# Pipeline granularity cut from two-slice slabs to single slices with four turn buffers, and first-batch start-up reordered (half-piece loads, setup moved later, separate distance table)

A Trainium2 kernel in raw Bass, reviewed for correctness before it was run.

## The reference

~~~python
import numpy as np
import jax
import jax.numpy as jnp
def _softmax(x, axis=-1):
    return jax.nn.softmax(x, axis=axis)
def _gelu(x):
    return jax.nn.gelu(x, approximate=True)
def _silu(x):
    return jax.nn.silu(x)
def _sigmoid(x):
    return jax.nn.sigmoid(x)
def _layernorm(x, axis=-1, eps=1e-05):
    m = jnp.mean(x, axis=axis, keepdims=True)
    v = jnp.var(x, axis=axis, keepdims=True)
    return (x - m) / jnp.sqrt(v + eps)
def _scatter_add(tgt, idx, src, axis=0):
    return tgt.at[idx].add(src)
def _segment_sum(src, seg, n):
    return jax.ops.segment_sum(src, seg, n)
kernel_name = 'mk_cond_resid_d2_seqx_r2_a4591e'
def setup_inputs(seed: int=0):
    np.random.seed(seed)
    _w = jnp.asarray
    def _rec_inputs():
        import jax
        import jax.numpy as jnp
        _rk = jax.random.key(seed)
        x = -7.109e-05 + 0.9999 * jax.random.normal(jax.random.fold_in(_rk, 1), (8, 512, 2048), jnp.float32)
        _lenS = 512 - jax.random.randint(jax.random.fold_in(_rk, 7), (8,), 0, max(1, 512 // 4) + 1, jnp.int32)
        _lenS2 = 512 - jax.random.randint(jax.random.fold_in(_rk, 8), (8,), 0, max(1, 512 // 4) + 1, jnp.int32)
        itok_B_0_15 = jax.random.randint(jax.random.fold_in(_rk, 11), (8,), 0, 16, jnp.int32)
        itok_B_9_3973 = jax.random.randint(jax.random.fold_in(_rk, 12), (8,), 9, 1987, jnp.int32)
        return (x, itok_B_0_15, itok_B_9_3973)
    x, itok_B_0_15, itok_B_9_3973 = _rec_inputs()
    def _L0_cond_setup():
        import jax, jax.numpy as jnp
        import numpy as np
        MAX_LORAS = 16
        IN, OUT = (2048, 2048)
        B, S = (8, 1024)
        key = jax.random.key(seed)
        k1, k2, k3 = jax.random.split(key, 3)
        x = jax.random.normal(k1, (B, S, IN), dtype=jnp.float32)
        adapter_ids = jax.random.randint(k2, (B,), 0, MAX_LORAS)
        weight = jax.random.normal(k3, (MAX_LORAS, OUT, IN), dtype=jnp.float32) * 0.02
        return {'x': x, 'adapter_ids': adapter_ids, 'weight': weight}
    _L0_cond_all = _L0_cond_setup()
    _L0_cond_in = {k: v for k, v in _L0_cond_all.items() if k in ('weight',)}
    del _L0_cond_all
    def _L1_cond_setup():
        import jax, jax.numpy as jnp
        import numpy as np
        from jax import lax
        B, E, T = (32, 256, 2048)
        K = 5
        PAD = (K - 1) // 2
        key = jax.random.key(seed)
        k1, k2, k3 = jax.random.split(key, 3)
        x = jax.random.normal(k1, (B, E, T), dtype=jnp.float32)
        length = jax.random.randint(k2, (B,), 1, T + 1, dtype=jnp.int64)
        conv_w = jax.random.normal(k3, (1, 1, K), dtype=jnp.float32) * (1.0 / np.sqrt(K))
        return {'x': x, 'length': length, 'conv_w': conv_w}
    _L1_cond_all = _L1_cond_setup()
    _L1_cond_in = {k: v for k, v in _L1_cond_all.items() if k in ('conv_w',)}
    del _L1_cond_all
    return {'x': x, 'itok_B_0_15': itok_B_0_15, 'itok_B_9_3973': itok_B_9_3973, 'L0_cond_weight': _L0_cond_in['weight'], 'L1_cond_conv_w': _L1_cond_in['conv_w']}
def reference(x, itok_B_0_15, itok_B_9_3973, L0_cond_weight, L1_cond_conv_w):
    import jax
    import jax.numpy as jnp
    def _L0_cond_ref(x, adapter_ids, weight):
        import jax, jax.numpy as jnp
        import numpy as np
        MAX_LORAS = 16
        IN, OUT = (2048, 2048)
        B, S = (8, 1024)
        w = weight[adapter_ids]
        return jnp.einsum('bsi,boi->bso', x, w)
    def _L1_cond_ref(x, length, conv_w):
        import jax, jax.numpy as jnp
        import numpy as np
        from jax import lax
        B, E, T = (32, 256, 2048)
        K = 5
        PAD = (K - 1) // 2
        mask = (jnp.arange(T)[None, :] < length[:, None]).astype(x.dtype)
        denom = length.astype(x.dtype)[:, None]
        y = jnp.einsum('bet,bt->be', x, mask) / denom
        yc = lax.conv_general_dilated(y[:, None, :], conv_w, window_strides=(1,), padding=[(PAD, PAD)], dimension_numbers=('NCH', 'OIH', 'NCH'))[:, 0, :]
        gate = jax.nn.sigmoid(yc)
        return x * gate[:, :, None]
    x = x + _L0_cond_ref(x, itok_B_0_15, L0_cond_weight)
    x = x + _L1_cond_ref(x, itok_B_9_3973, L1_cond_conv_w)
    return x
_drawn_inputs = setup_inputs
def setup_inputs(seed=0):
    import zlib
    import numpy as np
    out = dict(_drawn_inputs(seed))
    spreads = {}
    factors = {'L1_cond_conv_w': 4.09}
    for name, (base, spread) in spreads.items():
        noise = np.random.default_rng([zlib.crc32(name.encode()), seed]).standard_normal(out[name].shape)
        drawn = base * np.exp(spread * noise) if base else spread * noise
        out[name] = jnp.asarray(drawn.astype(out[name].dtype))
    for name, factor in factors.items():
        out[name] = (out[name] * factor).astype(out[name].dtype)
    return out
~~~

## The kernel before

This version passed the check below.

~~~python
from contextlib import ExitStack
import concourse.bass as bass
from concourse import mybir
ALU = mybir.AluOpType
ACT = mybir.ActivationFunctionType
AX_X = mybir.AxisListType.X
F32 = mybir.dt.float32
F32R = mybir.dt.float32r
BF16 = mybir.dt.bfloat16
I32 = mybir.dt.int32
P = 128
BLK = 32
QUADS = P // BLK
ROWS = 512
def lora_gate_program(nc, x, adapter_ids, lengths, weight, conv_w, out):
    B, S, D = x.shape
    ADAPTERS, OUT_DIM, _ = weight.shape
    TAPS = conv_w.shape[-1]
    PAD = (TAPS - 1) // 2
    assert S == ROWS and OUT_DIM == D and D % (QUADS * BLK) == 0
    CHUNKS = OUT_DIM // ROWS
    ST = S // P
    SLICES = D // P
    SLAB = 2
    SLABS = SLICES // SLAB
    PIECES = 2
    PSLABS = SLABS // PIECES
    PCOLS = D // QUADS // PIECES
    RB = ROWS // BLK
    SETS = 2
    OPERANDS = CHUNKS + 1
    LOAD_INC = 16 * QUADS
    x_v = x.rearrange("n (c b) (q g i) -> n q g b c i", b=BLK, q=QUADS, g=PIECES)
    w_v = weight.rearrange("a (m c b) (q g i) -> a m q g b c i", m=CHUNKS, b=BLK, q=QUADS, g=PIECES)
    res_v = x.rearrange("n (t p) (m j) -> n m p t j", p=P, m=CHUNKS)
    out_v = out.rearrange("n (t p) (m j) -> n m p t j", p=P, m=CHUNKS)
    with ExitStack() as ctx:
        def sb(name, shape, dt=F32):
            return ctx.enter_context(nc.sbuf_tensor(name, shape, dt))
        def sem(name):
            return ctx.enter_context(nc.semaphore(name))
        raw = [sb(f"raw{i}", [P, RB, PCOLS]) for i in range(2)]
        x_hi = sb("x_hi", [P, SLICES, ROWS], F32R)
        x_lo = sb("x_lo", [P, SLICES, ROWS], F32R)
        w_hi = sb("w_hi", [P, SLICES, ROWS], F32R)
        w_lo = sb("w_lo", [P, SLICES, ROWS], F32R)
        turned = [sb(f"turned{i}", [P, SLAB, ROWS]) for i in range(2)]
        x1 = sb("x1", [P, ST, D])
        column = sb("column", [P, ROWS])
        masked = [sb(f"masked{i}", [P, ROWS], BF16) for i in range(2)]
        band = sb("band", [P, 3, P])
        ids = sb("ids", [1, B], I32)
        len_i = sb("len_i", [P, B], I32)
        len_f = sb("len_f", [P, CHUNKS, B])
        len_inv = sb("len_inv", [P, B])
        taps = sb("taps", [P, TAPS])
        part = sb("part", [P, ST, CHUNKS])
        total = sb("total", [P, ST])
        mean = sb("mean", [P, ST + 2])
        gate = sb("gate", [P, ST])
        gate1 = sb("gate1", [P, ST])
        psum = ctx.enter_context(nc.psum_tensor("psum", [P, SETS, ST, ROWS], F32))
        consts_loaded = sem("consts_loaded")
        ids_loaded = sem("ids_loaded")
        raw_loaded = [sem(f"raw_loaded{i}") for i in range(2)]
        half_loaded = [sem(f"half_loaded{i}") for i in range(2)]
        raw_turned = [sem(f"raw_turned{i}") for i in range(2)]
        x_hi_ready = sem("x_hi_ready")
        w_hi_ready = sem("w_hi_ready")
        x_lo_ready = sem("x_lo_ready")
        w_lo_ready = sem("w_lo_ready")
        slab_used = sem("slab_used")
        sums_ready = sem("sums_ready")
        set_free = [sem(f"set_free{i}") for i in range(SETS)]
        residual_loaded = [sem(f"residual_loaded{m}") for m in range(CHUNKS)]
        added = sem("added")
        summed = sem("summed")
        total_ready = sem("total_ready")
        mean_ready = sem("mean_ready")
        conv_ready = sem("conv_ready")
        gate_read = sem("gate_read")
        gate_ready = sem("gate_ready")
        scaled = sem("scaled")
        stored = [sem(f"stored{m}") for m in range(CHUNKS)]
        iota_ready = sem("iota_ready")
        band_steps = sem("band_steps")
        setup_steps = sem("setup_steps")
        block = ctx.enter_context(nc.Block())
        def x_piece(g):
            return 2 * g
        def w_piece(m, g):
            return 2 * g + 1 if m == 0 else 2 * PIECES + (m - 1) * PIECES + g
        def before(b, n):
            return OPERANDS * PIECES // 2 * b + n // 2
        @block.sync
        def _(sp):
            sp.dma_start(ids[:, :], adapter_ids.rearrange("(a n) -> a n", a=1)).then_inc(ids_loaded, 16)
            def load(b, n, source, half=None, empty=False):
                if not empty:
                    sp.wait_ge(raw_turned[n % 2], PSLABS * before(b, n))
                cols = slice(0, PCOLS) if half is None else slice(half * PCOLS // 2, (half + 1) * PCOLS // 2)
                arrived = half_loaded if half == 0 else raw_loaded
                for q in range(QUADS):
                    sp.dma_start(raw[n % 2][BLK * q:BLK * (q + 1), :, cols],
                                 source(q)[:, :, :, cols].rearrange("n b c i -> (n b) c i")
                                 ).then_inc(arrived[n % 2], 16)
            def load_x(b, g, **how):
                load(b, x_piece(g), lambda q: x_v[bass.ds(b, 1), q, g], **how)
            def load_w(b, adapter, m, g, **how):
                load(b, w_piece(m, g), lambda q: w_v[bass.ds(adapter, 1), m, q, g], **how)
            def adapter_of(b):
                return sp.value_load(ids[0:1, bass.ds(b, 1)], min_val=0, max_val=ADAPTERS - 1)
            def chunks(b, adapter, ms):
                for m in ms:
                    for g in range(PIECES):
                        load_w(b, adapter, m, g)
            def start_batch(b, first=False):
                if first:
                    load_x(b, 0, half=0, empty=True)
                    sp.wait_ge(ids_loaded, 16)
                    adapter = adapter_of(b)
                    load_w(b, adapter, 0, 0, half=0, empty=True)
                    load_x(b, 0, half=1, empty=True)
                    load_w(b, adapter, 0, 0, half=1, empty=True)
                else:
                    adapter = adapter_of(b)
                for g in range(first, PIECES):
                    load_x(b, g)
                    load_w(b, adapter, 0, g)
                chunks(b, adapter, [1])
                for m in range(CHUNKS):
                    if not first:
                        sp.wait_ge(stored[m], b * 16)
                    sp.dma_start(x1[:, :, m * ROWS:(m + 1) * ROWS],
                                 res_v[bass.ds(b, 1), m].rearrange("n p t j -> (n p) t j")
                                 ).then_inc(residual_loaded[m], 16)
            start_batch(0, first=True)
            with sp.Fori(0, B - 1) as b:
                chunks(b, adapter_of(b), range(2, CHUNKS))
                start_batch(b + 1)
            chunks(B - 1, adapter_of(B - 1), range(2, CHUNKS))
            for m in range(CHUNKS):
                sp.wait_ge(stored[m], B * 16)
        def slab(t, k):
            return t[:, k * SLAB:(k + 1) * SLAB, :]
        @block.vector
        def _(dve):
            step = [0]
            def chain(ins, s=setup_steps):
                step[0] += 1
                ins.then_inc(s, 1)
                dve.wait_ge(s, step[0])
            dve.wait_ge(consts_loaded, 32)
            chain(nc.vector.memset(mean[:, :], 0.0))
            chain(nc.vector.tensor_copy(len_f[:, 0, :], len_i[:, :]))
            chain(nc.vector.reciprocal(len_inv[:, :], len_f[:, 0, :]))
            for m in range(1, CHUNKS):
                chain(nc.vector.tensor_scalar(len_f[:, m, :], len_f[:, 0, :], -float(m * ROWS), None, ALU.add))
            dve.wait_ge(iota_ready, 2)
            distance = turned[0][:, 0, 0:3 * P].rearrange("p (n m) -> p n m", n=3)
            term = turned[1][:, 0, 0:3 * P].rearrange("p (n m) -> p n m", n=3)
            chain(nc.vector.tensor_scalar(band[:, :, :], distance, 0.0, taps[:, 0:1], ALU.is_equal, ALU.mult))
            for j in range(1, TAPS):
                chain(nc.vector.tensor_scalar(term, distance, float(j), taps[:, j:j + 1], ALU.is_equal, ALU.mult))
                chain(nc.vector.tensor_tensor(band[:, :, :], band[:, :, :], term, ALU.add))
            def turn(b, n, t, to, halved=False):
                src = raw[n % 2][:, :, t * SLAB * BLK:(t + 1) * SLAB * BLK]
                if halved and t < PSLABS // 2:
                    dve.wait_ge(half_loaded[n % 2], LOAD_INC)
                else:
                    dve.wait_ge(raw_loaded[n % 2], LOAD_INC * (before(b, n) + 1))
                nc.vector.transpose(to[:, :, :].rearrange("p j (c b) -> p j c b", b=BLK),
                                    src.rearrange("p c (j a) -> p j c a", a=BLK)).then_inc(raw_turned[n % 2], 1)
            def turn_chunk(b, m):
                for k in range(SLABS):
                    done = (b * CHUNKS + m) * SLABS + k
                    dve.wait_ge(slab_used, done - SLABS + 1)
                    dve.wait_ge(w_lo_ready, done - 1)
                    if m == 1 and k == 0:
                        dve.wait_ge(x_lo_ready, (b + 1) * SLABS)
                    turn(b, w_piece(m, k // PSLABS), k % PSLABS, turned[k % 2])
            def turn_first(b, first=False):
                for k in range(SLABS):
                    done = b * CHUNKS * SLABS + k
                    if not first:
                        dve.wait_ge(slab_used, done - SLABS + 1)
                        if k == 0:
                            dve.wait_ge(w_lo_ready, done - 1)
                    if k > 0:
                        dve.wait_ge(x_lo_ready, b * SLABS + k)
                    turn(b, x_piece(k // PSLABS), k % PSLABS, turned[0], first and k < PSLABS)
                    if not first or k > 0:
                        dve.wait_ge(w_lo_ready, done)
                    turn(b, w_piece(0, k // PSLABS), k % PSLABS, turned[1], first and k < PSLABS)
                    dve.wait_ge(x_hi_ready, b * SLABS + k + 1)
                    nc.vector.tensor_tensor(slab(x_lo, k), turned[0][:, :, :], slab(x_hi, k).bitcast(F32),
                                            ALU.subtract).then_inc(x_lo_ready, 1)
            def finish_chunk(b, m):
                n = b * CHUNKS + m
                cols = slice(m * ROWS, (m + 1) * ROWS)
                dve.wait_ge(residual_loaded[m], (b + 1) * 16)
                for t in range(ST + 1):
                    if t < ST:
                        if t < ST - 1:
                            dve.wait_ge(sums_ready, n * (ST - 1) + t + 1)
                        else:
                            dve.wait_ge(slab_used, (n + 1) * SLABS)
                        nc.vector.tensor_tensor(x1[:, t, cols], psum[:, m % SETS, t, :], x1[:, t, cols],
                                                ALU.add).then_inc(set_free[m % SETS], 1)
                    if t > 0:
                        dve.wait_ge(set_free[m % SETS], (b * (CHUNKS // SETS) + m // SETS) * ST + t)
                        if t > 2:
                            dve.wait_ge(summed, n * ST + t - 2)
                        nc.vector.scalar_tensor_tensor(
                            out=masked[t % 2][:, :], in0=column[:, :], scalar=len_f[:, m, bass.ds(b, 1)],
                            in1=x1[:, t - 1, cols], op0=ALU.is_lt, op1=ALU.mult,
                            accum_out=part[:, t - 1, m:m + 1]).then_inc(summed, 1)
            def row_means(b):
                dve.wait_ge(summed, (b + 1) * CHUNKS * ST)
                nc.vector.tensor_reduce(total[:, :], part[:, :, :], AX_X, ALU.add).then_inc(total_ready, 1)
                dve.wait_ge(total_ready, b + 1)
                nc.vector.tensor_scalar(mean[:, 1:ST + 1], total[:, :], len_inv[:, bass.ds(b, 1)], None,
                                        ALU.mult).then_inc(mean_ready, 1)
            def batch_chunks(b):
                for m in range(1, CHUNKS):
                    turn_chunk(b, m)
                    finish_chunk(b, m - 1)
            turn_first(0, first=True)
            with dve.Fori(0, B - 1) as b:
                batch_chunks(b)
                turn_first(b + 1)
                finish_chunk(b, CHUNKS - 1)
                row_means(b)
            batch_chunks(B - 1)
            finish_chunk(B - 1, CHUNKS - 1)
            row_means(B - 1)
        @block.scalar
        def _(act):
            act.dma_start(len_i[:, :], lengths.rearrange("(a n) -> a n", a=1).to_broadcast([P, B])
                          ).then_inc(consts_loaded, 16)
            act.dma_start(taps[:, :], conv_w.rearrange("a b k -> (a b) k").to_broadcast([P, TAPS])
                          ).then_inc(consts_loaded, 16)
            def round_slab(b, n, t, hi, full, ready):
                act.wait_ge(raw_turned[n % 2], PSLABS * before(b, n) + t + 1)
                nc.scalar.copy(hi, full[:, :, :]).then_inc(ready, 1)
            def round_chunk(b, m):
                for k in range(SLABS):
                    round_slab(b, w_piece(m, k // PSLABS), k % PSLABS, slab(w_hi, k), turned[k % 2], w_hi_ready)
            def round_first(b):
                for k in range(SLABS):
                    round_slab(b, x_piece(k // PSLABS), k % PSLABS, slab(x_hi, k), turned[0], x_hi_ready)
                    round_slab(b, w_piece(0, k // PSLABS), k % PSLABS, slab(w_hi, k), turned[1], w_hi_ready)
            def store(b, m):
                act.wait_ge(scaled, b * CHUNKS + m + 1)
                act.dma_start(out_v[bass.ds(b, 1), m].rearrange("n p t j -> (n p) t j"),
                              x1[:, :, m * ROWS:(m + 1) * ROWS]).then_inc(stored[m], 16)
            def gate_and_store(b):
                act.wait_ge(conv_ready, b + 1)
                nc.scalar.activation(gate[:, :], psum[:, 1, 0, 0:ST], ACT.Sigmoid).then_inc(gate_read, 1)
                act.wait_ge(gate_read, b + 1)
                nc.scalar.add(gate1[:, :], gate[:, :], 1.0).then_inc(gate_ready, 1)
                act.wait_ge(gate_ready, b + 1)
                for m in range(CHUNKS):
                    cols = slice(m * ROWS, (m + 1) * ROWS)
                    for t in range(ST):
                        last = nc.scalar.mul(x1[:, t, cols], x1[:, t, cols], gate1[:, t:t + 1])
                    last.then_inc(scaled, 1)
                    if m > 0:
                        store(b, m - 1)
                store(b, CHUNKS - 1)
            round_first(0)
            with act.Fori(0, B - 1) as b:
                for m in range(1, CHUNKS):
                    round_chunk(b, m)
                round_first(b + 1)
                gate_and_store(b)
            for m in range(1, CHUNKS):
                round_chunk(B - 1, m)
            gate_and_store(B - 1)
        @block.gpsimd
        def _(pool):
            for n, shift in enumerate((0, -P, P)):
                last = nc.gpsimd.iota(turned[0][:, 0, n * P:(n + 1) * P], pattern=[[-1, P]], base=shift + PAD,
                                      channel_multiplier=1, allow_small_or_imprecise_dtypes=True)
            last.then_inc(iota_ready, 1)
            nc.gpsimd.iota(column[:, :], pattern=[[1, ROWS]], base=0, channel_multiplier=0,
                           allow_small_or_imprecise_dtypes=True).then_inc(iota_ready, 1)
            def split_chunk(b, m):
                for k in range(SLABS):
                    pool.wait_ge(w_hi_ready, (b * CHUNKS + m) * SLABS + k + 1)
                    full = turned[1 if m == 0 else k % 2]
                    nc.gpsimd.tensor_tensor(slab(w_lo, k), full[:, :, :], slab(w_hi, k).bitcast(F32),
                                            ALU.subtract).then_inc(w_lo_ready, 1)
            with pool.Fori(0, B) as b:
                for m in range(CHUNKS):
                    split_chunk(b, m)
        @block.tensor
        def _(pe):
            def multiply_slab(b, m, k):
                pe.wait_ge(w_lo_ready, (b * CHUNKS + m) * SLABS + k + 1)
                if m == 0:
                    pe.wait_ge(x_lo_ready, b * SLABS + k + 1)
                for t in range(ST):
                    for s in range(k * SLAB, (k + 1) * SLAB):
                        acc = psum[:, m % SETS, t, :]
                        rows = slice(t * P, (t + 1) * P)
                        last_slice = s == SLICES - 1
                        nc.tensor.matmul(acc, x_hi[:, s, rows], w_hi[:, s, :], start=(s == 0), stop=False)
                        nc.tensor.matmul(acc, x_hi[:, s, rows], w_lo[:, s, :], start=False, stop=False)
                        mm = nc.tensor.matmul(acc, x_lo[:, s, rows], w_hi[:, s, :], start=False, stop=last_slice)
                        if last_slice and t < ST - 1:
                            mm.then_inc(sums_ready, 1)
                mm.then_inc(slab_used, 1)
            def convolve(b):
                acc = psum[:, 1, 0, 0:ST]
                pe.wait_ge(mean_ready, b + 1)
                nc.tensor.matmul(acc, band[:, 0, :], mean[:, 1:ST + 1], start=True, stop=False)
                nc.tensor.matmul(acc, band[:, 1, :], mean[:, 0:ST], start=False, stop=False)
                nc.tensor.matmul(acc, band[:, 2, :], mean[:, 2:ST + 2], start=False, stop=True).then_inc(conv_ready, 1)
            def chunk(b, m, first=False, conv_of=None):
                if not first:
                    pe.wait_ge(set_free[m % SETS], (b * (CHUNKS // SETS) + m // SETS) * ST)
                    if m == 1:
                        pe.wait_ge(gate_ready, b)
                for k in range(SLABS):
                    multiply_slab(b, m, k)
                    if conv_of is not None and k == SLABS // 2:
                        convolve(conv_of)
            for m in range(SETS):
                chunk(0, m, first=True)
            with pe.Fori(0, B - 1) as b:
                for m in range(SETS, CHUNKS):
                    chunk(b, m)
                chunk(b + 1, 0, conv_of=b)
                chunk(b + 1, 1)
            for m in range(SETS, CHUNKS):
                chunk(B - 1, m)
            convolve(B - 1)
def kernel(x, itok_B_0_15, itok_B_9_3973, L0_cond_weight, L1_cond_conv_w):
    import numpy as np
    import concourse.bacc as bacc
    from concourse.bass_utils import run_bass_kernel_spmd
    arrays = {
        "x": np.ascontiguousarray(x),
        "adapter_ids": np.ascontiguousarray(itok_B_0_15),
        "lengths": np.ascontiguousarray(itok_B_9_3973),
        "weight": np.ascontiguousarray(L0_cond_weight),
        "conv_w": np.ascontiguousarray(L1_cond_conv_w),
    }
    nc = bacc.Bacc("TRN2", target_bir_lowering=False, num_devices=1)
    aps = {name: nc.dram_tensor(name, a.shape, mybir.dt.from_np(a.dtype), kind="ExternalInput").ap()
           for name, a in arrays.items()}
    out = nc.dram_tensor("out", arrays["x"].shape, F32, kind="ExternalOutput").ap()
    lora_gate_program(nc, aps["x"], aps["adapter_ids"], aps["lengths"], aps["weight"], aps["conv_w"], out)
    r = run_bass_kernel_spmd(nc, [arrays], core_ids=[0])
    return r.results[0]["out"]
~~~

## The change

The turn, round, split and multiply pipeline now works on one 128-row contraction slice at a time instead of a slab of two, with four small `turned` buffers in place of two large ones. Matrix work can then start after a smaller amount of preparation, and engines hand over more finely. All four pieces that the first batch needs for its first chunk arrive in halves. The length and band setup on the vector engine moves behind the first batch's turns, with a dedicated `distance` table and the `masked` scratch serving as temporary space.

~~~diff
--- before.py
+++ after.py
@@ -20,13 +20,12 @@
     assert S == ROWS and OUT_DIM == D and D % (QUADS * BLK) == 0
     CHUNKS = OUT_DIM // ROWS
     ST = S // P
     SLICES = D // P
-    SLAB = 2
-    SLABS = SLICES // SLAB
     PIECES = 2
-    PSLABS = SLABS // PIECES
+    PSLICES = SLICES // PIECES
     PCOLS = D // QUADS // PIECES
+    TURNED = 4
     RB = ROWS // BLK
     SETS = 2
     OPERANDS = CHUNKS + 1
     LOAD_INC = 16 * QUADS
@@ -43,12 +42,13 @@
         x_hi = sb("x_hi", [P, SLICES, ROWS], F32R)
         x_lo = sb("x_lo", [P, SLICES, ROWS], F32R)
         w_hi = sb("w_hi", [P, SLICES, ROWS], F32R)
         w_lo = sb("w_lo", [P, SLICES, ROWS], F32R)
-        turned = [sb(f"turned{i}", [P, SLAB, ROWS]) for i in range(2)]
+        turned = [sb(f"turned{i}", [P, ROWS]) for i in range(TURNED)]
         x1 = sb("x1", [P, ST, D])
         column = sb("column", [P, ROWS])
-        masked = [sb(f"masked{i}", [P, ROWS], BF16) for i in range(2)]
+        masked = sb("masked", [P, 2, ROWS], BF16)
+        distance = sb("distance", [P, 3, P])
         band = sb("band", [P, 3, P])
         ids = sb("ids", [1, B], I32)
         len_i = sb("len_i", [P, B], I32)
         len_f = sb("len_f", [P, CHUNKS, B])
@@ -68,9 +68,9 @@
         x_hi_ready = sem("x_hi_ready")
         w_hi_ready = sem("w_hi_ready")
         x_lo_ready = sem("x_lo_ready")
         w_lo_ready = sem("w_lo_ready")
-        slab_used = sem("slab_used")
+        slice_used = sem("slice_used")
         sums_ready = sem("sums_ready")
         set_free = [sem(f"set_free{i}") for i in range(SETS)]
         residual_loaded = [sem(f"residual_loaded{m}") for m in range(CHUNKS)]
         added = sem("added")
@@ -94,108 +94,121 @@
             return OPERANDS * PIECES // 2 * b + n // 2
         @block.sync
         def _(sp):
             sp.dma_start(ids[:, :], adapter_ids.rearrange("(a n) -> a n", a=1)).then_inc(ids_loaded, 16)
-            def load(b, n, source, half=None, empty=False):
-                if not empty:
-                    sp.wait_ge(raw_turned[n % 2], PSLABS * before(b, n))
-                cols = slice(0, PCOLS) if half is None else slice(half * PCOLS // 2, (half + 1) * PCOLS // 2)
-                arrived = half_loaded if half == 0 else raw_loaded
+            def load(b, n, source):
+                sp.wait_ge(raw_turned[n % 2], PSLICES * before(b, n))
+                for q in range(QUADS):
+                    sp.dma_start(raw[n % 2][BLK * q:BLK * (q + 1)],
+                                 source(q).rearrange("n b c i -> (n b) c i")).then_inc(raw_loaded[n % 2], 16)
+            def load_half(n, half, source):
+                if n >= 2:
+                    sp.wait_ge(raw_turned[n % 2], PSLICES * (before(0, n) - 1) + PSLICES // 2 * (half + 1))
+                cols = slice(half * PCOLS // 2, (half + 1) * PCOLS // 2)
                 for q in range(QUADS):
                     sp.dma_start(raw[n % 2][BLK * q:BLK * (q + 1), :, cols],
                                  source(q)[:, :, :, cols].rearrange("n b c i -> (n b) c i")
-                                 ).then_inc(arrived[n % 2], 16)
-            def load_x(b, g, **how):
-                load(b, x_piece(g), lambda q: x_v[bass.ds(b, 1), q, g], **how)
-            def load_w(b, adapter, m, g, **how):
-                load(b, w_piece(m, g), lambda q: w_v[bass.ds(adapter, 1), m, q, g], **how)
+                                 ).then_inc((raw_loaded if half else half_loaded)[n % 2], 16)
+            def x_at(b, g):
+                return lambda q: x_v[bass.ds(b, 1), q, g]
+            def w_at(adapter, m, g):
+                return lambda q: w_v[bass.ds(adapter, 1), m, q, g]
             def adapter_of(b):
                 return sp.value_load(ids[0:1, bass.ds(b, 1)], min_val=0, max_val=ADAPTERS - 1)
             def chunks(b, adapter, ms):
                 for m in ms:
                     for g in range(PIECES):
-                        load_w(b, adapter, m, g)
-            def start_batch(b, first=False):
-                if first:
-                    load_x(b, 0, half=0, empty=True)
-                    sp.wait_ge(ids_loaded, 16)
-                    adapter = adapter_of(b)
-                    load_w(b, adapter, 0, 0, half=0, empty=True)
-                    load_x(b, 0, half=1, empty=True)
-                    load_w(b, adapter, 0, 0, half=1, empty=True)
-                else:
-                    adapter = adapter_of(b)
-                for g in range(first, PIECES):
-                    load_x(b, g)
-                    load_w(b, adapter, 0, g)
+                        load(b, w_piece(m, g), w_at(adapter, m, g))
+            def start_batch(b, adapter, first=False):
+                if not first:
+                    for g in range(PIECES):
+                        load(b, x_piece(g), x_at(b, g))
+                        load(b, w_piece(0, g), w_at(adapter, 0, g))
                 chunks(b, adapter, [1])
                 for m in range(CHUNKS):
                     if not first:
                         sp.wait_ge(stored[m], b * 16)
                     sp.dma_start(x1[:, :, m * ROWS:(m + 1) * ROWS],
                                  res_v[bass.ds(b, 1), m].rearrange("n p t j -> (n p) t j")
                                  ).then_inc(residual_loaded[m], 16)
-            start_batch(0, first=True)
+            load_half(x_piece(0), 0, x_at(0, 0))
+            sp.wait_ge(ids_loaded, 16)
+            adapter = adapter_of(0)
+            load_half(w_piece(0, 0), 0, w_at(adapter, 0, 0))
+            load_half(x_piece(0), 1, x_at(0, 0))
+            load_half(w_piece(0, 0), 1, w_at(adapter, 0, 0))
+            for g in range(1, PIECES):
+                for half in range(2):
+                    load_half(x_piece(g), half, x_at(0, g))
+                    load_half(w_piece(0, g), half, w_at(adapter, 0, g))
+            start_batch(0, adapter, first=True)
             with sp.Fori(0, B - 1) as b:
                 chunks(b, adapter_of(b), range(2, CHUNKS))
-                start_batch(b + 1)
+                start_batch(b + 1, adapter_of(b + 1))
             chunks(B - 1, adapter_of(B - 1), range(2, CHUNKS))
             for m in range(CHUNKS):
                 sp.wait_ge(stored[m], B * 16)
-        def slab(t, k):
-            return t[:, k * SLAB:(k + 1) * SLAB, :]
+        def turned_x(k):
+            return turned[2 * (k % 2)]
+        def turned_w(m, k):
+            return turned[2 * (k % 2) + 1] if m == 0 else turned[k % TURNED]
         @block.vector
         def _(dve):
             step = [0]
-            def chain(ins, s=setup_steps):
+            def chain(ins):
                 step[0] += 1
-                ins.then_inc(s, 1)
-                dve.wait_ge(s, step[0])
-            dve.wait_ge(consts_loaded, 32)
-            chain(nc.vector.memset(mean[:, :], 0.0))
-            chain(nc.vector.tensor_copy(len_f[:, 0, :], len_i[:, :]))
-            chain(nc.vector.reciprocal(len_inv[:, :], len_f[:, 0, :]))
-            for m in range(1, CHUNKS):
-                chain(nc.vector.tensor_scalar(len_f[:, m, :], len_f[:, 0, :], -float(m * ROWS), None, ALU.add))
-            dve.wait_ge(iota_ready, 2)
-            distance = turned[0][:, 0, 0:3 * P].rearrange("p (n m) -> p n m", n=3)
-            term = turned[1][:, 0, 0:3 * P].rearrange("p (n m) -> p n m", n=3)
-            chain(nc.vector.tensor_scalar(band[:, :, :], distance, 0.0, taps[:, 0:1], ALU.is_equal, ALU.mult))
-            for j in range(1, TAPS):
-                chain(nc.vector.tensor_scalar(term, distance, float(j), taps[:, j:j + 1], ALU.is_equal, ALU.mult))
-                chain(nc.vector.tensor_tensor(band[:, :, :], band[:, :, :], term, ALU.add))
+                ins.then_inc(setup_steps, 1)
+                dve.wait_ge(setup_steps, step[0])
+            def prepare_lengths():
+                dve.wait_ge(consts_loaded, 32)
+                chain(nc.vector.memset(mean[:, :], 0.0))
+                chain(nc.vector.tensor_copy(len_f[:, 0, :], len_i[:, :]))
+                chain(nc.vector.reciprocal(len_inv[:, :], len_f[:, 0, :]))
+                for m in range(1, CHUNKS):
+                    chain(nc.vector.tensor_scalar(len_f[:, m, :], len_f[:, 0, :], -float(m * ROWS), None, ALU.add))
+            def prepare_band():
+                term = masked[:, :, :].rearrange("p a r -> p (a r)").bitcast(F32)[:, 0:3 * P]
+                term = term.rearrange("p (n m) -> p n m", n=3)
+                dve.wait_ge(iota_ready, 2)
+                chain(nc.vector.tensor_scalar(band[:, :, :], distance[:, :, :], 0.0, taps[:, 0:1],
+                                              ALU.is_equal, ALU.mult))
+                for j in range(1, TAPS):
+                    chain(nc.vector.tensor_scalar(term, distance[:, :, :], float(j), taps[:, j:j + 1],
+                                                  ALU.is_equal, ALU.mult))
+                    chain(nc.vector.tensor_tensor(band[:, :, :], band[:, :, :], term, ALU.add))
             def turn(b, n, t, to, halved=False):
-                src = raw[n % 2][:, :, t * SLAB * BLK:(t + 1) * SLAB * BLK]
-                if halved and t < PSLABS // 2:
-                    dve.wait_ge(half_loaded[n % 2], LOAD_INC)
+                if halved and t < PSLICES // 2:
+                    dve.wait_ge(half_loaded[n % 2], LOAD_INC * (before(b, n) + 1))
                 else:
                     dve.wait_ge(raw_loaded[n % 2], LOAD_INC * (before(b, n) + 1))
-                nc.vector.transpose(to[:, :, :].rearrange("p j (c b) -> p j c b", b=BLK),
-                                    src.rearrange("p c (j a) -> p j c a", a=BLK)).then_inc(raw_turned[n % 2], 1)
+                nc.vector.transpose(to[:, :].rearrange("p (c b) -> p c b", b=BLK),
+                                    raw[n % 2][:, :, t * BLK:(t + 1) * BLK]).then_inc(raw_turned[n % 2], 1)
             def turn_chunk(b, m):
-                for k in range(SLABS):
-                    done = (b * CHUNKS + m) * SLABS + k
-                    dve.wait_ge(slab_used, done - SLABS + 1)
-                    dve.wait_ge(w_lo_ready, done - 1)
+                for k in range(SLICES):
+                    done = (b * CHUNKS + m) * SLICES + k
+                    dve.wait_ge(slice_used, done - SLICES + 1)
+                    dve.wait_ge(w_lo_ready, done - 2)
                     if m == 1 and k == 0:
-                        dve.wait_ge(x_lo_ready, (b + 1) * SLABS)
-                    turn(b, w_piece(m, k // PSLABS), k % PSLABS, turned[k % 2])
+                        dve.wait_ge(x_lo_ready, (b + 1) * SLICES)
+                    turn(b, w_piece(m, k // PSLICES), k % PSLICES, turned_w(m, k))
             def turn_first(b, first=False):
-                for k in range(SLABS):
-                    done = b * CHUNKS * SLABS + k
+                def split_x(k):
+                    dve.wait_ge(x_hi_ready, b * SLICES + k + 1)
+                    nc.vector.tensor_tensor(x_lo[:, k, :], turned_x(k)[:, :], x_hi[:, k, :].bitcast(F32),
+                                            ALU.subtract).then_inc(x_lo_ready, 1)
+                for k in range(SLICES):
+                    done = b * CHUNKS * SLICES + k
                     if not first:
-                        dve.wait_ge(slab_used, done - SLABS + 1)
-                        if k == 0:
-                            dve.wait_ge(w_lo_ready, done - 1)
+                        dve.wait_ge(slice_used, done - SLICES + 1)
+                    if not first or k > 1:
+                        dve.wait_ge(w_lo_ready, done - 1)
+                    if k > 1:
+                        dve.wait_ge(x_lo_ready, b * SLICES + k - 1)
+                    turn(b, x_piece(k // PSLICES), k % PSLICES, turned_x(k), first)
+                    turn(b, w_piece(0, k // PSLICES), k % PSLICES, turned_w(0, k), first)
                     if k > 0:
-                        dve.wait_ge(x_lo_ready, b * SLABS + k)
-                    turn(b, x_piece(k // PSLABS), k % PSLABS, turned[0], first and k < PSLABS)
-                    if not first or k > 0:
-                        dve.wait_ge(w_lo_ready, done)
-                    turn(b, w_piece(0, k // PSLABS), k % PSLABS, turned[1], first and k < PSLABS)
-                    dve.wait_ge(x_hi_ready, b * SLABS + k + 1)
-                    nc.vector.tensor_tensor(slab(x_lo, k), turned[0][:, :, :], slab(x_hi, k).bitcast(F32),
-                                            ALU.subtract).then_inc(x_lo_ready, 1)
+                        split_x(k - 1)
+                split_x(SLICES - 1)
             def finish_chunk(b, m):
                 n = b * CHUNKS + m
                 cols = slice(m * ROWS, (m + 1) * ROWS)
                 dve.wait_ge(residual_loaded[m], (b + 1) * 16)
@@ -203,17 +216,17 @@
                     if t < ST:
                         if t < ST - 1:
                             dve.wait_ge(sums_ready, n * (ST - 1) + t + 1)
                         else:
-                            dve.wait_ge(slab_used, (n + 1) * SLABS)
+                            dve.wait_ge(slice_used, (n + 1) * SLICES)
                         nc.vector.tensor_tensor(x1[:, t, cols], psum[:, m % SETS, t, :], x1[:, t, cols],
                                                 ALU.add).then_inc(set_free[m % SETS], 1)
                     if t > 0:
                         dve.wait_ge(set_free[m % SETS], (b * (CHUNKS // SETS) + m // SETS) * ST + t)
                         if t > 2:
                             dve.wait_ge(summed, n * ST + t - 2)
                         nc.vector.scalar_tensor_tensor(
-                            out=masked[t % 2][:, :], in0=column[:, :], scalar=len_f[:, m, bass.ds(b, 1)],
+                            out=masked[:, t % 2, :], in0=column[:, :], scalar=len_f[:, m, bass.ds(b, 1)],
                             in1=x1[:, t - 1, cols], op0=ALU.is_lt, op1=ALU.mult,
                             accum_out=part[:, t - 1, m:m + 1]).then_inc(summed, 1)
             def row_means(b):
                 dve.wait_ge(summed, (b + 1) * CHUNKS * ST)
@@ -225,8 +238,10 @@
                 for m in range(1, CHUNKS):
                     turn_chunk(b, m)
                     finish_chunk(b, m - 1)
             turn_first(0, first=True)
+            prepare_lengths()
+            prepare_band()
             with dve.Fori(0, B - 1) as b:
                 batch_chunks(b)
                 turn_first(b + 1)
                 finish_chunk(b, CHUNKS - 1)
@@ -239,18 +254,20 @@
             act.dma_start(len_i[:, :], lengths.rearrange("(a n) -> a n", a=1).to_broadcast([P, B])
                           ).then_inc(consts_loaded, 16)
             act.dma_start(taps[:, :], conv_w.rearrange("a b k -> (a b) k").to_broadcast([P, TAPS])
                           ).then_inc(consts_loaded, 16)
-            def round_slab(b, n, t, hi, full, ready):
-                act.wait_ge(raw_turned[n % 2], PSLABS * before(b, n) + t + 1)
-                nc.scalar.copy(hi, full[:, :, :]).then_inc(ready, 1)
+            def round_slice(b, n, t, hi, full, ready):
+                act.wait_ge(raw_turned[n % 2], PSLICES * before(b, n) + t + 1)
+                nc.scalar.copy(hi, full[:, :]).then_inc(ready, 1)
+            def round_w(b, m, k):
+                round_slice(b, w_piece(m, k // PSLICES), k % PSLICES, w_hi[:, k, :], turned_w(m, k), w_hi_ready)
             def round_chunk(b, m):
-                for k in range(SLABS):
-                    round_slab(b, w_piece(m, k // PSLABS), k % PSLABS, slab(w_hi, k), turned[k % 2], w_hi_ready)
+                for k in range(SLICES):
+                    round_w(b, m, k)
             def round_first(b):
-                for k in range(SLABS):
-                    round_slab(b, x_piece(k // PSLABS), k % PSLABS, slab(x_hi, k), turned[0], x_hi_ready)
-                    round_slab(b, w_piece(0, k // PSLABS), k % PSLABS, slab(w_hi, k), turned[1], w_hi_ready)
+                for k in range(SLICES):
+                    round_slice(b, x_piece(k // PSLICES), k % PSLICES, x_hi[:, k, :], turned_x(k), x_hi_ready)
+                    round_w(b, 0, k)
             def store(b, m):
                 act.wait_ge(scaled, b * CHUNKS + m + 1)
                 act.dma_start(out_v[bass.ds(b, 1), m].rearrange("n p t j -> (n p) t j"),
                               x1[:, :, m * ROWS:(m + 1) * ROWS]).then_inc(stored[m], 16)
@@ -279,39 +296,39 @@
             gate_and_store(B - 1)
         @block.gpsimd
         def _(pool):
             for n, shift in enumerate((0, -P, P)):
-                last = nc.gpsimd.iota(turned[0][:, 0, n * P:(n + 1) * P], pattern=[[-1, P]], base=shift + PAD,
+                last = nc.gpsimd.iota(distance[:, n, :], pattern=[[-1, P]], base=shift + PAD,
                                       channel_multiplier=1, allow_small_or_imprecise_dtypes=True)
             last.then_inc(iota_ready, 1)
             nc.gpsimd.iota(column[:, :], pattern=[[1, ROWS]], base=0, channel_multiplier=0,
                            allow_small_or_imprecise_dtypes=True).then_inc(iota_ready, 1)
             def split_chunk(b, m):
-                for k in range(SLABS):
-                    pool.wait_ge(w_hi_ready, (b * CHUNKS + m) * SLABS + k + 1)
-                    full = turned[1 if m == 0 else k % 2]
-                    nc.gpsimd.tensor_tensor(slab(w_lo, k), full[:, :, :], slab(w_hi, k).bitcast(F32),
+                for k in range(SLICES):
+                    pool.wait_ge(w_hi_ready, (b * CHUNKS + m) * SLICES + k + 1)
+                    nc.gpsimd.tensor_tensor(w_lo[:, k, :], turned_w(m, k)[:, :], w_hi[:, k, :].bitcast(F32),
                                             ALU.subtract).then_inc(w_lo_ready, 1)
             with pool.Fori(0, B) as b:
                 for m in range(CHUNKS):
                     split_chunk(b, m)
         @block.tensor
         def _(pe):
-            def multiply_slab(b, m, k):
-                pe.wait_ge(w_lo_ready, (b * CHUNKS + m) * SLABS + k + 1)
-                if m == 0:
-                    pe.wait_ge(x_lo_ready, b * SLABS + k + 1)
-                for t in range(ST):
-                    for s in range(k * SLAB, (k + 1) * SLAB):
-                        acc = psum[:, m % SETS, t, :]
-                        rows = slice(t * P, (t + 1) * P)
-                        last_slice = s == SLICES - 1
-                        nc.tensor.matmul(acc, x_hi[:, s, rows], w_hi[:, s, :], start=(s == 0), stop=False)
-                        nc.tensor.matmul(acc, x_hi[:, s, rows], w_lo[:, s, :], start=False, stop=False)
-                        mm = nc.tensor.matmul(acc, x_lo[:, s, rows], w_hi[:, s, :], start=False, stop=last_slice)
-                        if last_slice and t < ST - 1:
+            def multiply(b, m, ks):
+                for k in ks:
+                    pe.wait_ge(w_lo_ready, (b * CHUNKS + m) * SLICES + k + 1)
+                    if m == 0:
+                        pe.wait_ge(x_lo_ready, b * SLICES + k + 1)
+                    for t in range(ST):
+                        mm = three_passes(m, k, t)
+                        if k == SLICES - 1 and t < ST - 1:
                             mm.then_inc(sums_ready, 1)
-                mm.then_inc(slab_used, 1)
+                    mm.then_inc(slice_used, 1)
+            def three_passes(m, k, t):
+                acc = psum[:, m % SETS, t, :]
+                rows = slice(t * P, (t + 1) * P)
+                nc.tensor.matmul(acc, x_hi[:, k, rows], w_hi[:, k, :], start=(k == 0), stop=False)
+                nc.tensor.matmul(acc, x_hi[:, k, rows], w_lo[:, k, :], start=False, stop=False)
+                return nc.tensor.matmul(acc, x_lo[:, k, rows], w_hi[:, k, :], start=False, stop=(k == SLICES - 1))
             def convolve(b):
                 acc = psum[:, 1, 0, 0:ST]
                 pe.wait_ge(mean_ready, b + 1)
                 nc.tensor.matmul(acc, band[:, 0, :], mean[:, 1:ST + 1], start=True, stop=False)
@@ -321,12 +338,14 @@
                 if not first:
                     pe.wait_ge(set_free[m % SETS], (b * (CHUNKS // SETS) + m // SETS) * ST)
                     if m == 1:
                         pe.wait_ge(gate_ready, b)
-                for k in range(SLABS):
-                    multiply_slab(b, m, k)
-                    if conv_of is not None and k == SLABS // 2:
-                        convolve(conv_of)
+                if conv_of is not None:
+                    multiply(b, m, range(SLICES // 2))
+                    convolve(conv_of)
+                    multiply(b, m, range(SLICES // 2, SLICES))
+                else:
+                    multiply(b, m, range(SLICES))
             for m in range(SETS):
                 chunk(0, m, first=True)
             with pe.Fori(0, B - 1) as b:
                 for m in range(SETS, CHUNKS):
~~~

## The check

The check is the build for the chip, then a run in the instruction-level simulator with its race detector on. The run must end, and the outputs must be finite and agree with the reference within bounds. The ways it can end:

A. it passes
B. a data race: two accesses to the same memory (SBUF, PSUM or DRAM) that nothing orders, a PSUM bank conflict among them
C. a semaphore race: a wait that different increments can meet, or an increment or clear that is not ordered with a wait and can change what the wait sees
D. deadlock or hang: instructions wait on each other for ever, whether the build finds the cycle, the simulator stops, or the run times out
E. NaN or inf turns up in an output or on the way
F. wrong values: finite, but they differ from the reference by more than the check allows
G. a read of memory that was never written or still holds another tile's data, or an access out of bounds
H. the build refuses the kernel: no space, an operand or instruction that the hardware rules do not allow, or a check of the builder such as low-precision accumulation
I. the chip stops the program with an error

## The review, before the run

Constants: 8 batches, CHUNKS 4, SLICES 16, PSLICES 8, ST 4, LOAD_INC 64. Slice `k` of chunk `m` in batch `b` has global index 64b+16m+k.

**Turn buffers (riskiest).** In chunk 0, x uses `turned[0]`/`[2]` and w uses `turned[1]`/`[3]`. Later chunks use `turned[k % 4]`.
- `turn_first`, k≥2: the last user of each buffer is slice k-2. `w_lo_ready >= done - 1` covers index done-2, and `x_lo_ready >= b*16+k-1` covers x slice k-2. Each implies that ACT's rounding read is over.
- `turn_first`, k=0 and 1, later batches: buffers 0 to 3 were last used by chunk 3's slices 12 to 15. At k=1, done-2 is exactly slice 15, the user of `turned[3]`. Safe with no slack.
- `turn_chunk`, m=1: k=0 and k=2 reuse x buffers, covered by the full `x_lo_ready` wait. k=1 reuses `turned[1]`, last read for w slice 14. `done - 2` = 64b+15 covers index 64b+14, again exact. k=3 needs index 64b+15 and the wait covers 64b+16.
- m≥2: the last user is done-4 and the wait covers done-3.

**Operand slices.** `slice_used >= done - 15` means the product at done-16 has finished. It precedes both turns, so ACT's `x_hi`/`w_hi` writes and Pool's `w_lo` writes follow through `raw_turned` and `w_hi_ready`. `split_x(k-1)` runs after iteration k's wait, so `x_lo` is covered too. `split_x` reads `turned` through `x_hi_ready`, which orders the vector engine's own read after write.

**Half loads.** For n=2 and 3, `load_half` waits for 4 turns (half 0) or 8 (half 1). Turns 0 to 3 read columns 0–127, and half 0 writes only those. DVE waits on `half_loaded` for 64 then 128, and on `raw_loaded` likewise. Increments toward 128 are issued only after every wait for 64 has passed, so no wait can be met by the wrong DMA. The following full load waits for 16 turns and its reader for 192: 64+64+64.

**Progress.** First-batch turns of chunk 0 need no product. Chunk m+1's turns need chunk m's products, and their PSUM set is freed by an earlier `finish_chunk`. `convolve` after eight slices of the next chunk 0 needs `row_means`, which DVE reaches after `turn_first(b+1)` without needing ACT's gate. No cycle.

**PE and PSUM.** Each (set, t) fills one bank. `start=(k == 0)` opens each group once and slice order is unchanged. `sums_ready` rises three times per chunk and `slice_used` sixteen, matching `n * (ST - 1) + t + 1` and `(n + 1) * SLICES`. The convolution's `start` clears a bank of set 1 while set 0 accumulates, and chunk 1 waits for `gate_ready`.

**Setup.** `prepare_lengths` and `prepare_band` precede the first `finish_chunk`, and `iota_ready` reaches 2 for both `distance` and `column`. The iotas no longer touch `turned`, so the early transposes meet no Pool write. `chain` finishes every `term` access before `masked` is used as output.

**Layout.** The 3-D transpose keeps 32-wide blocks. x and w both map partition 32q+a of slice k to column 512q+32k+a.

**Space and views (least trusted).** Large tensors take 32+128+8+32+2+2+1.5+1.5 = 207 KiB per partition, and the small ones under 0.5 KiB. The Trainium skill's SBUF page gives about 208 KiB usable, so it fits by roughly half a KiB if padding is small. `term` views 1024 bf16 of `masked` as 512 fp32 and uses 384. The flattening before `.bitcast(F32)` makes the run contiguous, but this is the only size-changing bitcast in the kernel. Build refusal is therefore the main residual risk.

**Numerics.** The three-pass split and accumulation order are unchanged.

Chances: A 82%, B 4%, C 2%, D 2%, E 1%, F 2%, G 1%, H 5%, I 1%.

Forecast: A

## The result

The version passed the check.

## Why

The version passed. Its pipeline now hands over single slices, so every wait that counts slabs had to be re-counted in slices. The tightest counts come out exact.

**Turn buffers in chunk 0.** Slice k uses `turned[2 * (k % 2)]` for x and the next buffer for w, so slice k-2 is the previous user. `dve.wait_ge(w_lo_ready, done - 1)` covers w indices up to done-2, and `dve.wait_ge(x_lo_ready, b * SLICES + k - 1)` covers x slices up to k-2. Both are exact. With `done - 2` in the first wait, the transpose at k=2 could have overwritten `turned[1]` while Pool still read w slice 0.

**Hand-over between chunks.**
- Chunk 1, k=1 reuses `turned[1]`, last read for w slice 14. `dve.wait_ge(w_lo_ready, done - 2)` is 64b+15, which covers exactly index 64b+14. `done - 3` would have allowed a race there.
- At k=1 of a later batch's chunk 0, `turned[3]` was last read for index 64b-1, and the wait value is 64b.

**Operand slices.** `dve.wait_ge(slice_used, done - SLICES + 1)` proves that PE has finished index done-16 before the turn. ACT's rounding and Pool's subtraction follow that turn through `raw_turned` and `w_hi_ready`.

**Half loads.** `half_loaded` now counts two rounds in the first batch, and the reader waits for `LOAD_INC * (before(b, n) + 1)`, which is 64 and then 128. Had the earlier `LOAD_INC` stayed, pieces 2 and 3 could have been turned before their first half arrived. In `load_half`, the wait for 4 or 8 turns protects the raw columns. It also keeps the second round of increments behind the waits for 64. `raw_loaded` gains 64 per piece in both load forms, so the first full load is awaited at 64·3 = 192.

**Late setup.** The iotas write `distance` instead of `turned[0]`. Had they stayed in `turned[0]`, nothing would have ordered the first transposes, which now run before setup, against Pool's writes. `term` lies in `masked`, and `chain` waits out each of its accesses before `finish_chunk` uses `masked`. `prepare_band` precedes `row_means(0)` on the same engine, so `mean_ready` also covers `band`.

**Progress.** On ACT, `round_first(b + 1)` stands before `gate_and_store(b)`. On DVE, `turn_first(b + 1)` stands before `finish_chunk(b, CHUNKS - 1)` and `row_means(b)`. The turns in `turn_first(b + 1)` therefore need only ACT work that comes ahead of that gate, and the gate's wait on `conv_ready` can be met by PE after eight slices. With the two ACT calls swapped, ACT would wait for a convolution whose mean lies behind turns that need ACT's rounding (not run).

**Sums.** Each accumulator still sees slices in ascending order with three passes each, so the numerics did not move.

**Space.** Large tensors come to 207 KiB per partition and small ones to about 380 bytes. The build accepted this, as it did the `bitcast(F32)` view of `masked`.

The evidence is two passes, before and after. No run with a wait loosened is shown, so which waits are needed rests on counting. The numerical margin and any speed gain are not shown.

## On a chip

The simulator pass does not show chip timing, nor whether the chip rounds the ScalarE copies into float32r as the simulator does; nothing shown settles either. The convolution's `start=True` clears the written-bits of a whole bank on the quadrants it touches, as the Trainium skill's PSUM page states. By the code, that bank's sums have been read by then and set 0 lies in other banks, so no harm is expected there.

## The review in hindsight

The forecast was right. What decided it was counting the last user of each turn buffer across chunk and batch borders: "`done - 2` = 64b+15 covers index 64b+14, again exact", and slice 15 at k=1 of a new batch. The half-load paragraph was equally useful, because it checked increments as well as bytes.

The progress paragraph has one real gap. It says DVE reaches `row_means` after `turn_first(b+1)` "without needing ACT's gate", but does not name the line that makes this so: ACT runs `round_first(b + 1)` before `gate_and_store(b)`. `turn_first` does need ACT, through `x_hi_ready` and `w_lo_ready`, so the claim depends on that order.

The bitcast and the tight space were sensible places for remaining doubt. The space sum already pointed to a fit, by roughly half a KiB and on the condition that padding is small.

## What to carry to other kernels

When a pipeline's granularity changes, recompute each wait from the last user of the buffer, and do it again where the buffer mapping changes between phases; here exact counts, with no slack, sat inside chunk 0 and at chunk and batch borders. When a once-used semaphore gets a second round without being cleared, check that its reader's threshold rises and that no old wait can be met by the new increments. When setup moves later, check that its scratch no longer shares memory with work that now runs first.
